# A change to a kernel

A Trainium2 kernel in raw Bass. Each change is traced through the code before it is run; then its result is given, and at the end why.

## The inputs

From the reference program:

~~~python
kernel_name = 'mk_conv_preact_d4_conv_nhwc192_r2_9f517b'
~~~

The reference program's inputs, by name, type and shape:

~~~text
x: float32 [4, 32, 32, 96]
L0_conv_in_proj_weight: float32 [384, 96]
L0_conv_out_proj_weight: float32 [96, 192]
L0_conv_x_proj_weight: float32 [4, 44, 192]
L0_conv_dt_projs_weight: float32 [4, 192, 12]
L0_conv_dt_projs_bias: float32 [4, 192]
L0_conv_A_logs: float32 [768, 16]
L0_conv_Ds: float32 [768]
L0_conv_out_norm_weight: float32 [192]
L0_conv_out_norm_bias: float32 [192]
L2_conv_in_proj_w: float32 [384, 96]
L2_conv_in_proj_b: float32 [384]
L2_conv_conv_w: float32 [192, 1, 3, 3]
L2_conv_conv_b: float32 [192]
L2_conv_x_proj_w: float32 [38, 192]
L2_conv_dt_proj_w: float32 [192, 6]
L2_conv_dt_proj_b: float32 [192]
L2_conv_A_log: float32 [192, 16]
L2_conv_Ds: float32 [192]
L2_conv_ln_g: float32 [192]
L2_conv_ln_b: float32 [192]
L2_conv_out_proj_w: float32 [96, 192]
L2_conv_out_proj_b: float32 [96]
L3_conv_in_proj_weight: float32 [384, 96]
L3_conv_out_proj_weight: float32 [96, 192]
L3_conv_x_proj_weight: float32 [4, 44, 192]
L3_conv_dt_projs_weight: float32 [4, 192, 12]
L3_conv_dt_projs_bias: float32 [4, 192]
L3_conv_A_logs: float32 [768, 16]
L3_conv_Ds: float32 [768]
L3_conv_out_norm_weight: float32 [192]
L3_conv_out_norm_bias: float32 [192]
~~~

## The kernel

This version passes the check below. Parts that the changes do not touch are left out, as marked.

~~~python
from contextlib import ExitStack, contextmanager
import concourse.bass as bass
from concourse import mybir
F32 = mybir.dt.float32
BF16 = mybir.dt.bfloat16
ALU = mybir.AluOpType
ACT = mybir.ActivationFunctionType
B, H, W, C = 4, 32, 32, 96
L = H * W
DI = 192
NS = 16
HALF = 512
BLK = 64
NBLK = DI // BLK
NP = NS // 2
RING = 3
ROUND = 12582912.0
GN_EPS = 1e-5
def halves():
    return [(i, slice(i * HALF, (i + 1) * HALF)) for i in range(L // HALF)]
@contextmanager
def cleared(nc):
    sems = []
    with ExitStack() as ctx:
        yield ctx, sems
    nc.clear_and_free_semaphores(sems)
    nc.all_engine_barrier()
def group_norm(nc, name, x_cm, g_cm, group_mean):
    with cleared(nc) as (ctx, sems):
        def sb(n, shape):
            return ctx.enter_context(nc.sbuf_tensor(f"{name}_{n}", shape, F32))
        def sem(n):
            sems.append(nc.alloc_semaphore(name=f"{name}_{n}"))
            return sems[-1]
# ... lines 35 to 43 left out
        ps = ctx.enter_context(nc.psum_tensor(f"{name}_ps", [C, 2, HALF], F32))
# ... lines 45 to 51 left out
            def chained(ins):
                done[0] += 1
                ins.then_inc(dve_step, 1)
                dve.wait_ge(dve_step, done[0])
# ... lines 56 to 76 left out
        def _(pe):
            pe.wait_ge(dve_step, n_stats)
            nc.tensor.matmul(ps[:, 0, 0:B], group_mean, mv[:, :, 0], start=True, stop=True).then_inc(means_ready, 1)
            pe.wait_ge(dve_step, n_stats + 4)
            nc.tensor.matmul(ps[:, 1, 0:B], group_mean, spread[:, :], start=True, stop=True).then_inc(vars_ready, 1)
        @block.scalar
        def _(act):
            act.preload_act_table_set("natural_log_exp_and_others")
            act.wait_ge(dve_step, n_stats + 5)
            nc.scalar.activation(logv[:, :], vare[:, :], ACT.Ln).then_inc(logs, 1)
            act.wait_ge(logs, 1)
            nc.scalar.activation(rstd[:, :], logv[:, :], ACT.Exp, scale=-0.5).then_inc(roots, 1)
def motif_layer(nc, x_cm, g_cm, ident, cols):
    with cleared(nc) as (ctx, sems):
        def sb(n, shape=(128, W, C)):
            return ctx.enter_context(nc.sbuf_tensor(f"motif_{n}", list(shape), F32))
        def sem(n):
            sems.append(nc.alloc_semaphore(name=f"motif_{n}"))
            return sems[-1]
        f, below, base, own, right, diag, cross, acc, val, rnd = (
            sb(n) for n in ("f", "below", "base", "own", "right", "diag", "cross", "acc", "val", "rnd"))
        ps = ctx.enter_context(nc.psum_tensor("motif_ps", [128, 8, HALF], F32))
# ... lines 99 to 123 left out
        def _(act):
            for k in range(banks_in):
                a, z = k * per_bank, min((k + 1) * per_bank, W)
                act.wait_ge(turned, k + 1)
                nc.scalar.copy(f[:, a:z, :], ps[:, k % 8, 0:(z - a) * C]).then_inc(f_ready, 1)
        @block.sync
        def _(sp):
            sp.wait_ge(below_ready, 1)
            sp.wait_ge(f_ready, banks_in)
            sp.dma_start(below[0:127, :, :], f[1:128, :, :]).then_inc(below_ready, 16)
        even, odd, mask = cols[:, 0:1], cols[:, 1:2], cols[:, 2:3]
        R, S = H - 2, C - 2
# ... lines 136 to 138 left out
            def chained(ins):
                done[0] += 1
                ins.then_inc(dve_step, 1)
                dve.wait_ge(dve_step, done[0])
            def floored(dst, a, b, rows, chans):
                d, v, r = (t[:, rows, chans] for t in (dst, val, rnd))
                chained(nc.vector.scalar_tensor_tensor(out=v, in0=a, scalar=0.5, in1=b, op0=ALU.mult, op1=ALU.mult))
                chained(nc.vector.tensor_scalar(r, v, ROUND, None, ALU.add))
                chained(nc.vector.tensor_scalar(r, r, ROUND, None, ALU.subtract))
                chained(nc.vector.tensor_tensor(v, r, v, ALU.is_gt))
                chained(nc.vector.tensor_tensor(d, r, v, ALU.subtract))
# ... lines 150 to 175 left out
    def __init__(self, keys):
        self.index = {k: i for i, (k, _) in enumerate(keys)}
        self.buf = dict(keys)
        self.nth, count = {}, [0, 0]
        for k, b in keys:
            self.nth[k] = count[b]
            count[b] += 1
        self.count, self.total = count, len(keys)
def scan_layer(nc, name, x_cm, g_cm, ident, cols_e, hbm, orders, dirs, rank, eps):
    assert orders == dirs == 1
    NJ = -(-dirs * NBLK // 2)
    NT = dirs * NP * NBLK
    RANKS = dirs * rank
    INJECT0 = NBLK + 1
    rows_of = [min(128, dirs * DI - 128 * j) for j in range(NJ)]
    with cleared(nc) as (ctx, sems):
        def sb(n, shape, dt=F32):
            return ctx.enter_context(nc.sbuf_tensor(f"{name}_{n}", shape, dt))
        def sem(n):
            sems.append(nc.alloc_semaphore(name=f"{name}_{n}"))
            return sems[-1]
# ... lines 197 to 211 left out
        pick = sb("pick", [128, 2 * NS, BLK], BF16)
# ... lines 213 to 230 left out
        bc = sb("bc", [128, dirs, L], BF16)
# ... lines 232 to 235 left out
        delta2 = sb("delta2", [128, dirs * NBLK, L])
        du2 = sb("du2", [128, dirs * NBLK, L])
        decay = sb("decay", [128, 2, L])
        inject = sb("inject", [128, 2, L])
        state = sb("state", [128, RING, L])
# ... lines 241 to 244 left out
        y_ps = ctx.enter_context(nc.psum_tensor(f"{name}_y_ps", [128, 3, HALF], F32))
        work0 = ctx.enter_context(nc.psum_tensor(f"{name}_work0", [128, L], F32))
        work1 = ctx.enter_context(nc.psum_tensor(f"{name}_work1", [128, L], F32))
        c_ps = ctx.enter_context(nc.psum_tensor(f"{name}_c_ps", [128, HALF], F32))
# ... lines 249 to 268 left out
        def wait_work(eng, b, key):
            eng.wait_ge(work_ready, b * uses.total + uses.index[key] + 1)
        def free_work(ins, key):
            ins.then_inc(work_free[uses.buf[key]], 1)
        def turn(b, o):
            return b * orders + o
# ... lines 275 to 294 left out
        def _(pe):
            pe.wait_ge(weights, 16 * len(loads))
            pe.wait_ge(set_up, n_setup)
            with pe.Fori(0, B) as b:
                def claim(key):
                    k = uses.buf[key]
                    pe.wait_ge(work_free[k], b * uses.count[k] + uses.nth[key] + 1)
                    return work[k]
                def product(key, rows, parts):
                    dst = claim(key)
                    for i, s in halves():
                        for n, (lhs, rhs) in enumerate(parts):
                            m = nc.tensor.matmul(dst[0:rows, s], lhs, rhs(i, s), start=(n == 0),
                                                 stop=(n == len(parts) - 1))
                    m.then_inc(work_ready, 1)
                def g_half(o):
                    img = g_cm[:, bass.ts(b, L)]
                    if o == 0:
                        return lambda i, s: img[:, s]
                    turned = img.rearrange("p (h w) -> p w h", w=W)
                    return lambda i, s: turned[:, i * (W // 2):(i + 1) * (W // 2), :]
                for o in range(orders):
# ... lines 317 to 342 left out
                    def spread_b(g, d, p):
                        G = it * dirs * NP + g
                        pe.wait_ge(bc_ready, it * dirs + d + 1)
                        pe.wait_ge(injected, (G - 1) * NBLK + INJECT0)
                        for i, s in halves():
                            m = nc.tensor.matmul(work[g % 2][:, s], pick[:, 2 * p:2 * p + 2, :], bc[:, d, s],
                                                 start=True, stop=True)
                        m.then_inc(b_ready, 1)
                    def spread_c(g, d, p):
                        G = it * dirs * NP + g
                        for i, s in halves():
                            pe.wait_ge(c_copied, G * 2 + i + 1)
                            nc.tensor.matmul(c_ps[:, :], pick[:, NS + 2 * p:NS + 2 * p + 2, :], bc[:, d, s],
                                             start=True, stop=True).then_inc(c_ready, 1)
                    def sum_states(t, c):
                        pe.wait_ge(multiplied, it * NT + t + 1 + RING + 1)
                        for i, s in halves():
                            src = read[:, t % RING, s]
                            if c < 2:
                                lhs = fold[:, BLK * (1 - c):BLK * (1 - c) + 128]
                                m = nc.tensor.matmul(y_ps[:, i, :], lhs, src, start=False, stop=(t == NT - 2))
                            else:
                                m = nc.tensor.matmul(y_ps[i * BLK:(i + 1) * BLK, 2, :], fold[:, BLK:2 * BLK], src,
                                                     start=False, stop=(t == NT - 1), skip_group_check=True)
                        m.then_inc(y_added, 1)
# ... lines 368 to 393 left out
        def _(act):
# ... lines 395 to 401 left out
            with act.Fori(0, B) as b:
                for o in range(orders):
# ... lines 404 to 456 left out
                    def copy_c(g):
                        G = it * dirs * NP + g
                        act.wait_ge(multiplied, G * NBLK + 1)
                        for i, s in halves():
                            act.wait_ge(c_ready, G * 2 + i + 1)
                            nc.scalar.copy(c_rows[:, g % 2, s], c_ps[:, :]).then_inc(c_copied, 1)
# ... lines 463 to 493 left out
        def _(pool):
            with pool.Fori(0, B) as b:
                for o in range(orders):
                    it = turn(b, o)
                    for t in range(NT):
                        g = t // NBLK
                        pool.wait_ge(scanned, it * NT + t + 1 + RING)
                        if t % NBLK == 0:
                            pool.wait_ge(c_copied, (it * dirs * NP + g) * 2 + 2 + 1)
                        pool.wait_ge(y_added, it * NT + t + 1)
                        nc.gpsimd.tensor_tensor(read[:, t % RING, :], state[:, t % RING, :], c_rows[:, g % 2, :],
                                                ALU.mult).then_inc(multiplied, 1)
        @block.vector
        def _(dve):
# ... lines 508 to 512 left out
            def setup(ins):
                n[0] += 1
                ins.then_inc(set_up, 1)
# ... lines 516 to 538 left out
            with dve.Fori(0, B) as b:
                for o in range(orders):
# ... lines 541 to 566 left out
                    for j in range(NJ):
# ... lines 568 to 578 left out
                        nc.vector.tensor_tensor(du[0:r, j, :], dl, u[0:r, j, :], ALU.mult).then_inc(sp_step, 1)
                    def inject_tile(t):
                        T, (d, p, c) = it * NT + t, tiles[t]
                        if p == 0 and c == 0:
                            dve.wait_ge(du2_in[d], (it + 1) * 16 * 2 * NBLK)
                        if c == 0:
                            dve.wait_ge(b_ready, it * dirs * NP + t // NBLK + 1)
                        dve.wait_ge(scanned, T - 1 + RING)
                        nc.vector.tensor_tensor(inject[:, t % 2, :], du2[:, d * NBLK + c, :], work[p % 2][:, :],
                                                ALU.mult).then_inc(injected, 1)
                    inject_tile(0)
                    for t, (d, p, c) in enumerate(tiles):
                        T = it * NT + t
                        if t + 1 < NT:
                            inject_tile(t + 1)
                        dve.wait_ge(injected, T + 1 + INJECT0)
                        dve.wait_ge(decay_ready, T + 1)
                        dve.wait_ge(multiplied, T + 2)
                        way = slice(None, None, 1 if d == 0 else -1)
                        nc.vector.tensor_tensor_scan(state[:, t % RING, way], decay[:, t % 2, way],
                                                     inject[:, t % 2, way], 0.0, ALU.mult, ALU.add).then_inc(scanned, 1)
                dve.wait_ge(y_out, 3 * orders * (b + 1))
                dve.sem_inc(y_summed, 1)
# ... lines 602 to 616 left out
                key = ("out", 0, 0)
                wait_work(dve, b, key)
                xs = x_cm[:, bass.ts(b, L)]
                nc.vector.scalar_tensor_tensor(out=xs, in0=work[uses.buf[key]][0:C, :], scalar=out_bias[:, 0:1],
                                               in1=xs, op0=ALU.add, op1=ALU.add).then_inc(x_added, 1)
                dve.wait_ge(x_added, b + 1)
                dve.sem_inc(work_free[uses.buf[key]], 1)
TURN_TILES = 2 * NP * NBLK
GROUPS = 2 * NP
DECAYS, STATES, READS = 2, 2, 3
LAG = 3
FINISH = {("z", 0): (1, 2), ("mean", 0): (4, 5), ("z", 1): (7, 8), ("var", 0): (10, 11), ("out", 0): (28, 29)}
PREPARE = [{("u", 0): (13, 14), ("u", 1): (16, 17), ("u", 2): (19, 20), ("bc", 0): (22, 23), ("bc", 1): (25, 26),
            ("dt", 0): (31, 32), ("dt", 1): (34, 35), ("dt", 2): (37, 38)},
           {("u", 0): (4, 5), ("u", 1): (7, 8), ("bc", 0): (10, 11), ("bc", 1): (16, 17), ("dt", 0): (19, 20),
            ("u", 2): (22, 23), ("dt", 1): (28, 29), ("dt", 2): (37, 38)}]
ACT_FINISH = {("square", 0): 10, ("square", 1): 11, ("silu", 0): 12, ("rstd", 0): 15, ("affine", 0): 18,
              ("affine", 1): 19}
ACT_PREPARE = [{("hi", 0): 27, ("mid", 0): 28, ("hi", 1): 30, ("mid", 1): 33, ("exp", 0): 36, ("one", 0): 36,
# ... lines 636 to 640 left out
DVE_FINISH = {("join", 0): 3, ("join", 1): 4, ("centre", 0): 8, ("centre", 1): 9, ("scale", 0): 16, ("scale", 1): 17,
              ("gate", 0): 20, ("gate", 1): 20, ("residual", 0): 34}
DVE_PREPARE = [{("rest", 0): 27, ("lo", 0): 29, ("rest", 1): 30, ("lo", 1): 33, ("fix", 0): 38, ("part", 0): 38,
# ... lines 644 to 648 left out
POOL_PREPARE = [{("delta", 0): 38, ("delta", 1): 41, ("delta", 2): 45},
                {("delta", 0): 36, ("delta", 1): 39, ("delta", 2): 45}]
FINISH_STEPS = {"square", "silu", "rstd", "affine", "join", "centre", "scale", "gate", "residual"}
def steps_at(t, turn, prepare, finish={}):
    table = {**(finish if turn.finish else {}), **prepare[turn.r]}
    return [key for key, at in table.items() if at == t]
def side_uses(r, finish):
    table = {**(FINISH if finish else {}), **PREPARE[r]}
    return sorted((t, key, i) for key, ts in table.items() for i, t in enumerate(ts))
class BankUses:
    def __init__(self):
        self.head = {(key, i): n for n, (_, key, i) in enumerate(side_uses(0, False))}
        self.n_head = len(self.head) + 2
        self.body = {}
        for first in (True, False):
            n, table = 0, {}
            for r in range(2):
                sides = side_uses(r, r == 0 and not first)
                for t in range(TURN_TILES):
                    if t % NBLK == 0:
                        for i in range(2):
                            table[r, "C", t // NBLK + 1, i] = n
                            n += 1
                    for at, key, i in sides:
                        if at == t:
                            table[r, key, i] = n
                            n += 1
            self.body[first] = (table, n)
    def base(self, b, first):
        if first:
            return self.n_head
        return b * self.body[False][1] + (self.n_head + self.body[True][1] - self.body[False][1])
def cross_scan_layer(nc, name, x_cm, g_cm, ident, cols_e, hbm, rank, eps):
    DIRS, NT, RANKS = 2, TURN_TILES, 32 + rank
    NJ = DIRS * NBLK // 2
    bank = BankUses()
    with cleared(nc) as (ctx, sems):
        def sb(n, shape, dt=F32):
            return ctx.enter_context(nc.sbuf_tensor(f"{name}_{n}", shape, dt))
        def sem(n):
            sems.append(nc.alloc_semaphore(name=f"{name}_{n}"))
            return sems[-1]
# ... lines 691 to 703 left out
        pick = sb("pick", [128, 2 * NS, BLK], BF16)
# ... lines 705 to 708 left out
                 (dt_bias, "dt_bias"), (a_neg, "a_logs"), (skip_w, "skip"), (norm_w, "norm"), (w_o_a, "w_o_a"), (w_o_b, "w_o_b")]
        u = sb("u", [128, NJ, L])
        bc = sb("bc", [128, 2, DIRS, L], BF16)
        t_e, t_l, t_r, t_w = (sb(n, [128, L]) for n in ("t_e", "t_l", "t_r", "t_w"))
        delta = sb("delta", [128, NJ, L])
        du_01 = sb("du_01", [128, NJ - 1, L])
        du = [du_01[:, 0, :], du_01[:, 1, :], u[:, NJ - 1, :]]
        delta2 = sb("delta2", [128, DIRS * NBLK, L])
        du2 = sb("du2", [128, DIRS * NBLK, L])
        decay = sb("decay", [128, DECAYS, L])
        state = sb("state", [128, STATES, L])
        inject = sb("inject", [128, 2, L])
        read = sb("read", [128, READS, L])
        c_rows = sb("c_rows", [128, 2, L])
        y_a = sb("y_a", [128, L])
        y_b_ranks = sb("y_b_ranks", [BLK + RANKS, L])
        y_b, ranks = y_b_ranks[0:BLK, :], y_b_ranks[BLK:BLK + RANKS, :]
        e_of = [t_e, t_r, t_e]
        raw_of = [t_w, t_l]
        y_ps = ctx.enter_context(nc.psum_tensor(f"{name}_y_ps", [128, 3, HALF], F32))
        b_ps = [ctx.enter_context(nc.psum_tensor(f"{name}_b_ps{k}", [128, L], F32)) for k in range(2)]
        side_ps = ctx.enter_context(nc.psum_tensor(f"{name}_side_ps", [128, HALF], F32))
        y_flat = y_ps[:, 0:2, :].rearrange("p a n -> p (a n)")
        (weights, set_up, consts, ranked, side_ready, side_free, bc_hi, bc_rest, bc_mid, bc_ready, sp_abs, sp_exp, sp_one,
         sp_log, sp_part, sp_delta, sp_du, decay_ready, scanned, injected, b_ready, multiplied, y_added, y_free, y_out,
         joined, centred, squared, logged, rooted, scaled, affine, silued, gated, x_added) = (
            sem(s) for s in (
                "weights", "set_up", "consts", "ranked", "side_ready", "side_free", "bc_hi", "bc_rest", "bc_mid", "bc_ready",
                "sp_abs", "sp_exp", "sp_one", "sp_log", "sp_part", "sp_delta", "sp_du", "decay_ready", "scanned", "injected",
                "b_ready", "multiplied", "y_added", "y_free", "y_out", "joined", "centred", "squared", "logged",
                "rooted", "scaled", "affine", "silued", "gated", "x_added"))
        delta2_in = [sem(f"delta2_in{d}") for d in range(DIRS)]
        du2_in = [sem(f"du2_in{d}") for d in range(DIRS)]
        PER_DIR = 16 * 2 * NBLK
        MULT0, SCAN0, SUM0, INJECT0 = STATES + 2, DECAYS, READS, NBLK + 1
        class Turn:
            def __init__(self, b, r, first):
                self.b, self.r, self.first = b, r, first
                self.number = b * 2 + r
                self.finish = r == 0 and not first
                self.table, self.base = bank.body[first][0], bank.base(b, first)
                self.next = self.number + 1
                self.next_image = b if r == 0 else ((b + 1) % B)
                self.next_order = 1 - r
                self.done_image = b - 1 if self.finish else None
            def use(self, *key):
                return self.table[(self.r, *key)] + self.base
        class Head:
            next, next_image, next_order, done_image, finish = 0, 0, 0, None, False
            def use(self, key, i):
                return bank.head[key, i]
        class Tail:
            done_image, finish = B - 1, True
            base = bank.base(B, False)
            def use(self, key, i):
                order = [(k, h) for _, k, h in side_uses(0, True) if k in FINISH]
                return self.base + order.index((key, i))
        def over_turns(eng, turn):
            for r in range(2):
                turn(Turn(0, r, True))
            with eng.Fori(1, B) as b:
                for r in range(2):
                    turn(Turn(b, r, False))
        def wait_side(eng, n):
            eng.wait_ge(side_free, n + 2)
# ... lines 774 to 777 left out
        def _(sp):
            for t, key in loads:
                sp.dma_start(t[tuple(slice(None) for _ in t.shape)], hbm[key]).then_inc(weights, 16)
            def copy_blocks(n, q):
                j, half = q // 2, q % 2
                rows = slice(half * BLK, half * BLK + BLK)
                sp.wait_ge(sp_delta, n * NJ + j + 1)
                sp.wait_ge(sp_du, n * NJ + j + 1)
                for side in range(2):
                    to = slice(side * BLK, side * BLK + BLK)
                    sp.dma_start(delta2[to, q, :], delta[rows, j, :]).then_inc(delta2_in[q // NBLK], 16)
                    sp.dma_start(du2[to, q, :], du[j][rows, :]).then_inc(du2_in[q // NBLK], 16)
            def copies(n, running):
                if running:
                    sp.wait_ge(y_added, n * NT - NT // 2 + SUM0)
                for q in range(NBLK):
                    copy_blocks(n, q)
                sp.wait_ge(y_added, n * NT + SUM0)
                for q in range(NBLK, 2 * NBLK):
                    copy_blocks(n, q)
# ... lines 798 to 803 left out
        def _(pe):
            pe.wait_ge(weights, 16 * len(loads))
            pe.wait_ge(set_up, n_setup)
            def g_half(image, order, i):
                img = g_cm[:, bass.ts(image, L)]
                if order == 0:
                    return img[:, i * HALF:(i + 1) * HALF]
                return img.rearrange("p (h w) -> p w h", w=W)[:, i * (W // 2):(i + 1) * (W // 2), :]
            def side(turn, key, i):
                kind, j = key
                n, s = turn.use(key, i), slice(i * HALF, (i + 1) * HALF)
                if kind == "u":
                    o = turn.next_order
                    rows, parts = 128, [(w_u[:, j * 128:(j + 1) * 128], g_half(turn.next_image, o, i))]
                elif kind == "bc":
                    k = turn.next_order * 2 + j
                    wait_side(pe, turn.use(("u", 1), 1))
                    rows, parts = 128, [(w_bc_a[:, k, :], u[:, 0, s]), (w_bc_b[:, k, :], u[0:BLK, 1, s])]
                elif kind == "dt":
                    pe.wait_ge(ranked, turn.next * 4 + 4)
                    rows, parts = 128, [(w_dt[:, turn.next_order, j * 128:(j + 1) * 128], ranks[:, s])]
                elif kind == "z":
                    rows, parts = 128, [(w_z[:, j * 128:(j + 1) * 128], g_half(turn.done_image, 0, i))]
                elif kind == "mean":
                    pe.wait_ge(joined, 2 * turn.done_image + 2)
                    rows, parts = 128, [(mean_w[:, :], y_a[:, s]), (mean_w[0:BLK, :], y_b[:, s])]
                elif kind == "var":
                    pe.wait_ge(squared, 2 * turn.done_image + 2)
                    rows, parts = 128, [(mean_w[:, :], t_e[:, s]), (mean_w[0:BLK, :], t_r[0:BLK, s])]
                else:
                    pe.wait_ge(gated, 2 * turn.done_image + 2)
                    rows, parts = C, [(w_o_a[:, :], y_a[:, s]), (w_o_b[:, :], y_b[:, s])]
                pe.wait_ge(side_free, n + 1)
                for k, (lhs, rhs) in enumerate(parts):
                    m = nc.tensor.matmul(side_ps[0:rows, :], lhs, rhs, start=(k == 0), stop=(k == len(parts) - 1))
                m.then_inc(side_ready, 1)
            def spread_b(number, order, g):
                d, p = g // NP, g % NP
                pe.wait_ge(bc_ready, number * 2 + d + 1)
                pe.wait_ge(injected, (number * GROUPS + g - 1) * NBLK + INJECT0)
                for i, s in halves():
                    m = nc.tensor.matmul(b_ps[g % 2][:, s], pick[:, 2 * p:2 * p + 2, :], bc[:, order, d, s],
                                         start=True, stop=True)
                m.then_inc(b_ready, 1)
            def spread_c(number, order, g, use):
                d, p = g // NP, g % NP
                pe.wait_ge(bc_ready, number * 2 + d + 1)
                for i, s in halves():
                    pe.wait_ge(side_free, use + i + 1)
                    nc.tensor.matmul(side_ps[:, :], pick[:, NS + 2 * p:NS + 2 * p + 2, :], bc[:, order, d, s],
                                     start=True, stop=True).then_inc(side_ready, 1)
            def turn_of(turn):
                o, number = turn.r, turn.number
                sides = side_uses(turn.r, turn.finish)
                for t, (d, p, c) in enumerate(tiles):
                    if c == 0:
                        def ahead(n):
                            g = t // NBLK + n
                            return (number, o, g) if g < GROUPS else (turn.next, turn.next_order, g - GROUPS)
                        spread_b(*ahead(2))
                        spread_c(*ahead(1), turn.use("C", t // NBLK + 1, 0))
                    for at, key, i in sides:
                        if at == t:
                            side(turn, key, i)
                    if t == 0:
                        pe.wait_ge(y_free, number + 1)
                    pe.wait_ge(multiplied, number * NT + t + 1 + MULT0)
                    for i, s in halves():
                        src = read[:, t % READS, s]
                        if c < 2:
                            lhs = fold[:, BLK * (1 - c):BLK * (1 - c) + 128]
                            m = nc.tensor.matmul(y_ps[:, i, :], lhs, src, start=(t == 0), stop=(t == NT - 2))
                        else:
                            m = nc.tensor.matmul(y_ps[i * BLK:(i + 1) * BLK, 2, :], fold[:, BLK:2 * BLK], src,
                                                 start=(t == 2), stop=(t == NT - 1), skip_group_check=True)
                    m.then_inc(y_added, 1)
                    if t == 3:
                        for i, s in halves():
                            nc.tensor.matmul(y_ps[:, i, :], skip_diag[:, o, 0, :], u[:, 0, s], start=False, stop=False)
                    if t == 6:
                        for i, s in halves():
                            nc.tensor.matmul(y_ps[i * BLK:(i + 1) * BLK, 2, :], skip_diag[0:BLK, o, 1, 0:BLK],
                                             u[0:BLK, 1, s], start=False, stop=False, skip_group_check=True)
            for _, key, i in side_uses(0, False):
                side(Head(), key, i)
            spread_b(0, 0, 0)
            spread_b(0, 0, 1)
            spread_c(0, 0, 0, bank.n_head - 2)
            over_turns(pe, turn_of)
            for _, key, i in side_uses(0, True):
                if key in FINISH:
                    side(Tail(), key, i)
        @block.scalar
        def _(act):
            act.preload_act_table_set("natural_log_exp_and_others")
            act.wait_ge(weights, 16 * len(loads))
            nc.scalar.activation(a_neg[:, :, :, :], a_neg[:, :, :, :], ACT.Exp).then_inc(consts, 1)
            act.wait_ge(consts, 1)
            nc.scalar.mul(a_neg[:, :, :, :], a_neg[:, :, :, :], -1.0).then_inc(consts, 1)
            act.wait_ge(consts, 2)
            act.wait_ge(set_up, n_setup)
            def take(turn, key, i):
# ... lines 906 to 908 left out
                if kind == "u":
                    if j == 2 and not isinstance(turn, Head):
                        act.wait_ge(du2_in[1], turn.next * PER_DIR)
                    ins = nc.scalar.copy(u[:, j, s], side_ps[:, :])
                elif kind == "bc":
# ... lines 914 to 917 left out
                elif kind == "dt":
                    bias = dt_bias[:, turn.next_order, j:j + 1]
                    if not isinstance(turn, Head):
                        for d in range(DIRS):
                            act.wait_ge(delta2_in[d], turn.next * PER_DIR)
                        act.wait_ge(sp_delta, turn.next * NJ)
                        act.wait_ge(sp_du, turn.next * NJ)
                    if j == 1 and turn.finish:
                        act.wait_ge(x_added, turn.done_image + 1)
                    if j == 2:
                        act.wait_ge(sp_delta, turn.next * NJ + 1)
                    nc.scalar.activation(e_of[j][:, s], side_ps[:, :], ACT.Abs, bias=bias).then_inc(sp_abs, 1)
                    ins = nc.scalar.activation(delta[:, j, s], side_ps[:, :], ACT.Relu, bias=bias)
# ... lines 931 to 938 left out
                else:
                    if not isinstance(turn, Tail):
                        act.wait_ge(sp_delta, turn.next * NJ)
                    ins = nc.scalar.copy(t_r[0:C, s], side_ps[0:C, :])
                ins.then_inc(side_free, 1)
            def step(turn, kind, j):
                if kind in FINISH_STEPS:
                    done = turn.done_image
                if kind == "square":
                    act.wait_ge(centred, 2 * done + 2)
                    if j == 0:
                        nc.scalar.activation(t_e[:, :], y_a[:, :], ACT.Square).then_inc(squared, 1)
                    else:
                        nc.scalar.activation(t_r[0:BLK, :], y_b[:, :], ACT.Square).then_inc(squared, 1)
                elif kind == "silu":
                    wait_side(act, turn.use(("z", 1), 1))
                    nc.scalar.activation(t_w[:, :], t_w[:, :], ACT.Silu).then_inc(silued, 1)
                    nc.scalar.activation(t_l[0:BLK, :], t_l[0:BLK, :], ACT.Silu).then_inc(silued, 1)
                    act.preload_act_table_set("natural_log_exp_and_others")
                elif kind == "rstd":
                    wait_side(act, turn.use(("var", 0), 1))
                    nc.scalar.activation(t_e[:, :], t_e[:, :], ACT.Exp, scale=-0.5).then_inc(rooted, 1)
                elif kind == "affine":
                    act.wait_ge(scaled, 2 * done + 2)
                    y, r = ((y_a, 128), (y_b, BLK))[j]
                    nc.scalar.activation(y[:, :], y[:, :], ACT.Identity, bias=norm_w[0:r, 1, j:j + 1],
                                         scale=norm_w[0:r, 0, j:j + 1]).then_inc(affine, 1)
                elif kind == "hi":
                    wait_side(act, turn.use(("bc", j), 1))
                    nc.scalar.copy(bc[:, turn.next_order, j, :], raw_of[j][:, :]).then_inc(bc_hi, 1)
                elif kind == "mid":
                    act.wait_ge(bc_rest, turn.next * 2 + j + 1)
                    nc.scalar.copy(bc[BLK:128, turn.next_order, j, :], raw_of[j][BLK:128, :]).then_inc(bc_mid, 1)
                elif kind == "exp":
                    act.wait_ge(sp_abs, (turn.next * NJ + j) * 2 + 2)
                    nc.scalar.activation(e_of[j][:, :], e_of[j][:, :], ACT.Exp, scale=-1.0).then_inc(sp_exp, 1)
                elif kind == "one":
                    n = turn.next * NJ + j
                    act.wait_ge(sp_exp, n + 1)
                    act.wait_ge(bc_ready, turn.next * 2 + 2)
                    if j > 0:
                        act.wait_ge(sp_part, n * 2)
                    nc.scalar.activation(t_w[:, :], e_of[j][:, :], ACT.Identity, bias=1.0).then_inc(sp_one, 1)
                else:
                    act.wait_ge(sp_one, turn.next * NJ + j + 1)
                    nc.scalar.activation(t_l[:, :], t_w[:, :], ACT.Ln).then_inc(sp_log, 1)
            def take_y(number, order):
                act.wait_ge(y_added, (number + 1) * NT + SUM0)
                to_a, to_b = (y_a, y_b) if order == 0 else (t_e, t_l)
                if order == 1:
                    act.wait_ge(sp_delta, (number + 2) * NJ)
                    act.wait_ge(sp_part, (number + 2) * 2 * NJ)
                nc.scalar.copy(to_a[:, :], y_flat).then_inc(y_out, 1)
                for i, s in halves():
                    nc.scalar.copy(to_b[0:BLK, s], y_ps[i * BLK:(i + 1) * BLK, 2, :]).then_inc(y_out, 1)
                act.wait_ge(y_out, 3 * (number + 1))
                act.sem_inc(y_free, 1)
            def copy_c(G, slot, use):
                act.wait_ge(multiplied, (G - 1) * NBLK + MULT0)
                for i, s in halves():
                    act.wait_ge(side_ready, use + i + 1)
                    nc.scalar.copy(c_rows[:, slot, s], side_ps[:, :]).then_inc(side_free, 1)
            def turn_of(turn):
                o, number = turn.r, turn.number
                sides = side_uses(turn.r, turn.finish)
                for t, (d, p, c) in enumerate(tiles):
                    if p == 0 and c == 0:
                        act.wait_ge(delta2_in[d], (number + 1) * PER_DIR)
                    act.wait_ge(scanned, number * NT + t - DECAYS + 1 + SCAN0)
                    nc.scalar.activation(decay[:, t % DECAYS, :], delta2[:, d * NBLK + c, :], ACT.Exp,
                                         scale=a_neg[:, o * 2 + d, c, p:p + 1]).then_inc(decay_ready, 1)
                    for at, key, i in sides:
                        if at == t - LAG:
                            take(turn, key, i)
                    if c == 0:
                        g = t // NBLK
                        if g > 0:
                            use = turn.use("C", g, 0)
                        else:
                            use = turn.base - 2 if o == 0 else bank.body[turn.first][0][0, "C", GROUPS, 0] + turn.base
                        copy_c(number * GROUPS + g, g % 2, use)
                    if t == 2 and not (turn.first and o == 0):
                        take_y(number - 1, 1 - o)
                    for kind, j in steps_at(t, turn, ACT_PREPARE, ACT_FINISH):
                        step(turn, kind, j)
# ... lines 1024 to 1048 left out
        def _(pool):
            def step(turn, kind, j):
                pool.wait_ge(sp_part, (turn.next * NJ + j) * 2 + 2)
                nc.gpsimd.tensor_tensor(delta[:, j, :], delta[:, j, :], e_of[j][:, :], ALU.subtract).then_inc(sp_delta, 1)
            def turn_of(turn):
                number = turn.number
                for t in range(NT):
                    g = t // NBLK
                    pool.wait_ge(scanned, number * NT + t + 1 + SCAN0)
                    if t % NBLK == 0:
                        if g > 0:
                            use = turn.use("C", g, 1)
                        else:
                            use = turn.base - 1 if turn.r == 0 else (
                                bank.body[turn.first][0][0, "C", GROUPS, 1] + turn.base)
                        wait_side(pool, use)
                    pool.wait_ge(y_added, number * NT + t - READS + 1 + SUM0)
                    nc.gpsimd.tensor_tensor(read[:, t % READS, :], state[:, t % STATES, :], c_rows[:, g % 2, :],
                                            ALU.mult).then_inc(multiplied, 1)
                    for kind, j in steps_at(t, turn, POOL_PREPARE):
                        step(turn, kind, j)
# ... lines 1070 to 1073 left out
        def _(dve):
# ... lines 1075 to 1079 left out
            def setup(ins):
                n[0] += 1
                ins.then_inc(set_up, 1)
# ... lines 1083 to 1099 left out
            assert n[0] == n_setup
            def step(turn, kind, j):
                if kind in FINISH_STEPS:
                    done = turn.done_image
                    y, t_of, r = ((y_a, (t_e, t_r, t_w), 128), (y_b, (t_l, t_r, t_l), BLK))[j]
                if kind == "join":
                    dve.wait_ge(y_out, 6 * done + 6)
                    dst = y[:, :].rearrange("p (h w) -> p w h", w=W)
                    nc.vector.tensor_tensor(dst, dst, t_of[0][0:r, :].rearrange("p (w h) -> p w h", h=H),
                                            ALU.add).then_inc(joined, 1)
                elif kind == "centre":
                    wait_side(dve, turn.use(("mean", 0), 1))
                    nc.vector.tensor_tensor(y[:, :], y[:, :], t_r[0:r, :], ALU.subtract).then_inc(centred, 1)
                elif kind == "scale":
                    dve.wait_ge(rooted, done + 1)
                    nc.vector.tensor_tensor(y[:, :], y[:, :], t_e[0:r, :], ALU.mult).then_inc(scaled, 1)
                elif kind == "gate":
                    dve.wait_ge(affine, 2 * done + 2)
                    dve.wait_ge(silued, 2 * done + 2)
                    nc.vector.tensor_tensor(y[:, :], y[:, :], t_of[2][0:r, :], ALU.mult).then_inc(gated, 1)
                elif kind == "residual":
                    wait_side(dve, turn.use(("out", 0), 1))
                    xs = x_cm[:, bass.ts(done, L)]
                    nc.vector.tensor_tensor(xs, xs, t_r[0:C, :], ALU.add).then_inc(x_added, 1)
                elif kind == "rest":
                    dve.wait_ge(bc_hi, turn.next * 2 + j + 1)
                    raw = raw_of[j][BLK:128, :]
                    nc.vector.tensor_tensor(raw, raw, bc[BLK:128, turn.next_order, j, :],
                                            ALU.subtract).then_inc(bc_rest, 1)
                elif kind == "lo":
                    dve.wait_ge(bc_mid, turn.next * 2 + j + 1)
                    low = bc[96:128, turn.next_order, j, :]
                    nc.vector.tensor_tensor(low, raw_of[j][96:128, :], low, ALU.subtract).then_inc(bc_ready, 1)
                elif kind == "fix":
                    dve.wait_ge(sp_log, turn.next * NJ + j + 1)
                    nc.vector.scalar_tensor_tensor(out=t_w[:, :], in0=t_w[:, :], scalar=1.0, in1=t_l[:, :],
                                                   op0=ALU.subtract, op1=ALU.subtract).then_inc(sp_part, 1)
                elif kind == "du":
                    if not isinstance(turn, Head):
                        for d in range(DIRS):
                            dve.wait_ge(du2_in[d], turn.next * PER_DIR)
                    dve.wait_ge(sp_delta, turn.next * NJ + j + 1)
                    nc.vector.tensor_tensor(du[j], delta[:, j, :], u[:, j, :], ALU.mult).then_inc(sp_du, 1)
                else:
                    dve.wait_ge(sp_part, (turn.next * NJ + j) * 2 + 1)
                    nc.vector.scalar_tensor_tensor(out=e_of[j][:, :], in0=t_w[:, :], scalar=0.0, in1=e_of[j][:, :],
                                                   op0=ALU.max, op1=ALU.subtract).then_inc(sp_part, 1)
            def inject_tile(number, t):
                T, (d, p, c) = number * NT + t, tiles[t]
                if p == 0 and c == 0:
                    dve.wait_ge(du2_in[d], (number + 1) * PER_DIR)
                if c == 0:
                    dve.wait_ge(b_ready, number * GROUPS + t // NBLK + 1)
                dve.wait_ge(scanned, T - 1 + SCAN0)
                nc.vector.tensor_tensor(inject[:, t % 2, :], du2[:, d * NBLK + c, :], b_ps[p % 2][:, :],
                                        ALU.mult).then_inc(injected, 1)
            def turn_of(turn):
                number = turn.number
                for t, (d, p, c) in enumerate(tiles):
                    T = number * NT + t
                    inject_tile(number + (t + 1) // NT, (t + 1) % NT)
                    dve.wait_ge(injected, T + 1 + INJECT0)
                    dve.wait_ge(decay_ready, T + 1)
                    dve.wait_ge(multiplied, T - STATES + 1 + MULT0)
                    way = slice(None, None, 1 if d == 0 else -1)
                    nc.vector.tensor_tensor_scan(state[:, t % STATES, way], decay[:, t % DECAYS, way],
                                                 inject[:, t % 2, way], 0.0, ALU.mult, ALU.add).then_inc(scanned, 1)
                    for kind, j in steps_at(t, turn, DVE_PREPARE, DVE_FINISH):
                        step(turn, kind, j)
            for j in range(DIRS):
                step(Head(), "rest", j)
                step(Head(), "lo", j)
            for j in range(NJ):
                step(Head(), "fix", j)
                step(Head(), "part", j)
            for j in range(NJ):
                step(Head(), "du", j)
            inject_tile(0, 0)
            over_turns(dve, turn_of)
            for kind in ("join", "centre", "scale", "gate"):
                for j in range(2):
                    step(Tail(), kind, j)
            step(Tail(), "residual", 0)
def network(nc, hbm, out):
    with ExitStack() as ctx:
        def sb(n, shape):
            return ctx.enter_context(nc.sbuf_tensor(n, shape, F32))
# ... lines 1187 to 1192 left out
        loaded = ctx.enter_context(nc.semaphore("loaded"))
        stored = ctx.enter_context(nc.semaphore("stored"))
        with nc.Block() as block:
            @block.sync
            def _(sp):
                sp.dma_start(x_cm[:, :], hbm["x"]).then_inc(loaded, 16)
                sp.dma_start(ident[:, :], hbm["ident"]).then_inc(loaded, 16)
                sp.dma_start(group_mean[:, :], hbm["group_mean"]).then_inc(loaded, 16)
                sp.dma_start(state_cols[:, :], hbm["state_cols"]).then_inc(loaded, 16)
                sp.dma_start(row_cols[:, :], hbm["row_cols"]).then_inc(loaded, 16)
                sp.wait_ge(loaded, 5 * 16)
        def ssm(n, orders, dirs, rank, conv, eps):
            weights = {k[3:]: v for k, v in hbm.items() if k.startswith(n + "_")}
            group_norm(nc, f"{n}_gn", x_cm[:, :], g_cm[:, :], group_mean[:, :])
            if conv:
                scan_layer(nc, n, x_cm, g_cm, ident[:, :], state_cols, weights, orders, dirs, rank, eps)
            else:
                cross_scan_layer(nc, n, x_cm, g_cm, ident[:, :], state_cols, weights, rank, eps)
# ... lines 1211 to 1217 left out
            def _(sp):
                sp.dma_start(out, x_cm[:, :]).then_inc(stored, 16)
                sp.wait_ge(stored, 16)
def _ssm_arrays(np, n, in_w, out_w, xp, dtw, dtb, a_logs, ds, norm_w, norm_b, orders, dirs):
# ... lines 1222 to 1225 left out
    def tiles(v):
        r = np.zeros((256,), np.float32)
        r[:DI] = v
        return r.reshape(2, 128).T
    wt = in_w.T
    r = {"w_u": np.concatenate([wt[:, :DI], wt[:, :DI]], 1), "w_z": np.concatenate([wt[:, DI:], wt[:, DI:DI + BLK]], 1)}
    bc = np.stack([np.tile(xp[k, rank:].T, (1, 4)) for k in flat], 1)
# ... lines 1233 to 1254 left out
def kernel(**inputs):
# ... lines 1256 to 1283 left out
    hbm = {k[3:]: nc.dram_tensor(k, a.shape, mybir.dt.from_np(a.dtype), kind="ExternalInput").ap()
           for k, a in arrays.items()}
    out = nc.dram_tensor("out_y", [C, B * L], F32, kind="ExternalOutput").ap()
# ... lines 1287 to 1290 left out
~~~

## The check

Each version is built for the chip and then run in the instruction-level simulator with its race detector on. The run must end, and the outputs must be finite and agree with the reference within bounds. A version can fail by a data race, a semaphore race, a deadlock, NaN or inf, wrong values, a read of memory that it has not written, or a refusal by the build. The simulator fills memory that was never written with NaN and refuses most reads of bytes that still belong to an earlier tile. The race detector takes semaphore waits and drains, with what follows from them, as order. Queue order serves between TensorE's matmuls and transposes, except in the row-tile case below; on another engine it does not order a compute instruction's write after an earlier compute instruction's read, whatever the distance. It also counts as data races, when nothing orders them, two engines on one PSUM bank and 32-partition quadrant, reads included; two matmuls from different row tiles of one tiling mode into one bank and quadrant; and two Pool instructions in which different Q7 cores both read or both write the same 16 partitions, the cores being counted from each operand's start partition. A wait on an engine's compute instruction covers its earlier compute instructions. Most reads of SBUF or PSUM bytes last written under another tensor's name are refused, padding included.

## Change 1, to the kernel above

~~~diff
--- before.py
+++ after.py
@@ -623,7 +623,7 @@
                 dve.sem_inc(work_free[uses.buf[key]], 1)
 TURN_TILES = 2 * NP * NBLK
 GROUPS = 2 * NP
-DECAYS, STATES, READS = 2, 2, 3
+SCAN0, STATES, READS = 2, 2, 3
 LAG = 3
 FINISH = {("z", 0): (1, 2), ("mean", 0): (4, 5), ("z", 1): (7, 8), ("var", 0): (10, 11), ("out", 0): (28, 29)}
 PREPARE = [{("u", 0): (13, 14), ("u", 1): (16, 17), ("u", 2): (19, 20), ("bc", 0): (22, 23), ("bc", 1): (25, 26),
@@ -715,7 +715,6 @@
         du = [du_01[:, 0, :], du_01[:, 1, :], u[:, NJ - 1, :]]
         delta2 = sb("delta2", [128, DIRS * NBLK, L])
         du2 = sb("du2", [128, DIRS * NBLK, L])
-        decay = sb("decay", [128, DECAYS, L])
         state = sb("state", [128, STATES, L])
         inject = sb("inject", [128, 2, L])
         read = sb("read", [128, READS, L])
@@ -726,7 +725,8 @@
         e_of = [t_e, t_r, t_e]
         raw_of = [t_w, t_l]
         y_ps = ctx.enter_context(nc.psum_tensor(f"{name}_y_ps", [128, 3, HALF], F32))
-        b_ps = [ctx.enter_context(nc.psum_tensor(f"{name}_b_ps{k}", [128, L], F32)) for k in range(2)]
+        b_ps = ctx.enter_context(nc.psum_tensor(f"{name}_b_ps", [128, L], F32))
+        decay_ps = ctx.enter_context(nc.psum_tensor(f"{name}_decay_ps", [128, L], F32))
         side_ps = ctx.enter_context(nc.psum_tensor(f"{name}_side_ps", [128, HALF], F32))
         y_flat = y_ps[:, 0:2, :].rearrange("p a n -> p (a n)")
         (weights, set_up, consts, ranked, side_ready, side_free, bc_hi, bc_rest, bc_mid, bc_ready, sp_abs, sp_exp, sp_one,
@@ -740,7 +740,7 @@
         delta2_in = [sem(f"delta2_in{d}") for d in range(DIRS)]
         du2_in = [sem(f"du2_in{d}") for d in range(DIRS)]
         PER_DIR = 16 * 2 * NBLK
-        MULT0, SCAN0, SUM0, INJECT0 = STATES + 2, DECAYS, READS, NBLK + 1
+        MULT0, SUM0, INJECT0 = STATES + 2, READS, NBLK + 1
         class Turn:
             def __init__(self, b, r, first):
                 self.b, self.r, self.first = b, r, first
@@ -840,9 +840,9 @@
             def spread_b(number, order, g):
                 d, p = g // NP, g % NP
                 pe.wait_ge(bc_ready, number * 2 + d + 1)
-                pe.wait_ge(injected, (number * GROUPS + g - 1) * NBLK + INJECT0)
+                pe.wait_ge(injected, (number * GROUPS + g) * NBLK + INJECT0)
                 for i, s in halves():
-                    m = nc.tensor.matmul(b_ps[g % 2][:, s], pick[:, 2 * p:2 * p + 2, :], bc[:, order, d, s],
+                    m = nc.tensor.matmul(b_ps[:, s], pick[:, 2 * p:2 * p + 2, :], bc[:, order, d, s],
                                          start=True, stop=True)
                 m.then_inc(b_ready, 1)
             def spread_c(number, order, g, use):
@@ -856,12 +856,12 @@
                 o, number = turn.r, turn.number
                 sides = side_uses(turn.r, turn.finish)
                 for t, (d, p, c) in enumerate(tiles):
+                    g = t // NBLK + 1
+                    ahead = (number, o, g) if g < GROUPS else (turn.next, turn.next_order, 0)
                     if c == 0:
-                        def ahead(n):
-                            g = t // NBLK + n
-                            return (number, o, g) if g < GROUPS else (turn.next, turn.next_order, g - GROUPS)
-                        spread_b(*ahead(2))
-                        spread_c(*ahead(1), turn.use("C", t // NBLK + 1, 0))
+                        spread_c(*ahead, turn.use("C", g, 0))
+                    if c == 1:
+                        spread_b(*ahead)
                     for at, key, i in sides:
                         if at == t:
                             side(turn, key, i)
@@ -887,7 +887,6 @@
             for _, key, i in side_uses(0, False):
                 side(Head(), key, i)
             spread_b(0, 0, 0)
-            spread_b(0, 0, 1)
             spread_c(0, 0, 0, bank.n_head - 2)
             over_turns(pe, turn_of)
             for _, key, i in side_uses(0, True):
@@ -1004,8 +1003,8 @@
                 for t, (d, p, c) in enumerate(tiles):
                     if p == 0 and c == 0:
                         act.wait_ge(delta2_in[d], (number + 1) * PER_DIR)
-                    act.wait_ge(scanned, number * NT + t - DECAYS + 1 + SCAN0)
-                    nc.scalar.activation(decay[:, t % DECAYS, :], delta2[:, d * NBLK + c, :], ACT.Exp,
+                    act.wait_ge(scanned, number * NT + t + SCAN0)
+                    nc.scalar.activation(decay_ps[:, :], delta2[:, d * NBLK + c, :], ACT.Exp,
                                          scale=a_neg[:, o * 2 + d, c, p:p + 1]).then_inc(decay_ready, 1)
                     for at, key, i in sides:
                         if at == t - LAG:
@@ -1151,21 +1150,24 @@
                 if c == 0:
                     dve.wait_ge(b_ready, number * GROUPS + t // NBLK + 1)
                 dve.wait_ge(scanned, T - 1 + SCAN0)
-                nc.vector.tensor_tensor(inject[:, t % 2, :], du2[:, d * NBLK + c, :], b_ps[p % 2][:, :],
+                nc.vector.tensor_tensor(inject[:, t % 2, :], du2[:, d * NBLK + c, :], b_ps[:, :],
                                         ALU.mult).then_inc(injected, 1)
             def turn_of(turn):
                 number = turn.number
                 for t, (d, p, c) in enumerate(tiles):
                     T = number * NT + t
-                    inject_tile(number + (t + 1) // NT, (t + 1) % NT)
+                    inject_tile(number, t)
+                    if t > 0:
+                        for kind, j in steps_at(t - 1, turn, DVE_PREPARE, DVE_FINISH):
+                            step(turn, kind, j)
                     dve.wait_ge(injected, T + 1 + INJECT0)
                     dve.wait_ge(decay_ready, T + 1)
                     dve.wait_ge(multiplied, T - STATES + 1 + MULT0)
                     way = slice(None, None, 1 if d == 0 else -1)
-                    nc.vector.tensor_tensor_scan(state[:, t % STATES, way], decay[:, t % DECAYS, way],
+                    nc.vector.tensor_tensor_scan(state[:, t % STATES, way], decay_ps[:, way],
                                                  inject[:, t % 2, way], 0.0, ALU.mult, ALU.add).then_inc(scanned, 1)
-                    for kind, j in steps_at(t, turn, DVE_PREPARE, DVE_FINISH):
-                        step(turn, kind, j)
+                for kind, j in steps_at(NT - 1, turn, DVE_PREPARE, DVE_FINISH):
+                    step(turn, kind, j)
             for j in range(DIRS):
                 step(Head(), "rest", j)
                 step(Head(), "lo", j)
@@ -1174,7 +1176,6 @@
                 step(Head(), "part", j)
             for j in range(NJ):
                 step(Head(), "du", j)
-            inject_tile(0, 0)
             over_turns(dve, turn_of)
             for kind in ("join", "centre", "scale", "gate"):
                 for j in range(2):
~~~

### Trace

1. Hunks in order.
 - `DECAYS` goes and `SCAN0` becomes a module constant of 2.
 - The SBUF tensor `decay` is removed.
 - `b_ps` shrinks from two [128, L] PSUM tensors to one, and `decay_ps` [128, L] is new.
 - `SCAN0` leaves the local tuple.
 - `spread_b` waits for NBLK more `injected` and writes the single `b_ps`.
 - PE `turn_of` issues `spread_c` at c==0 and `spread_b` one group ahead at c==1. The head loses `spread_b(0, 0, 1)`.
 - ACT writes `decay_ps` after `scanned` at `number*NT + t + SCAN0`.
 - DVE injects tile t in iteration t, runs the steps of t-1 before scan t, and runs the steps of NT-1 after the loop. The head's `inject_tile(0, 0)` is removed.

2. Space and names. PSUM was 3 + 2 + 2 + 1 = 8 banks (`y_ps`, two `b_ps`, `side_ps`). It is now 3 + 2 + 2 + 1 again. SBUF shrinks by 8 KiB per partition. `SCAN0` resolves globally inside `cross_scan_layer`. The base increment of `scanned` is in left-out setup lines, and the value 2 is unchanged. No printed line still names `DECAYS`.

3. Operand legality. ACT writes fp32 into `decay_ps`, and the Trainium skill's PSUM page allows a ScalarE write of a 4-byte dtype. The scan takes `decay_ps[:, way]` from PSUM and `inject` from SBUF. The same page limits a VectorE instruction to one PSUM tensor input, and there is exactly one. `inject_tile` likewise has one, `b_ps`. Each `decay_ps` tile is written whole by ACT before the scan reads it.

4. Is `decay_ps` exclusive? Counts below are net of the bases. Decay T waits for T scans, so scans 0..T-1 have finished. Scan T waits `decay_ready` at T+1. At T=0 ACT writes, then the scan reads. At T=24 the write follows scan 23. At T=47 the same holds, and the next turn's t=0 needs 48 scans. ACT and DVE never hold those banks together.

5. Is `b_ps` exclusive? For global group G, `spread_b` waits `injected` at 3G + INJECT0, so tiles 0..3G-1 are injected. G=0 needs 0, G=1 needs 3, G=15 needs 45, and the next turn's group 0 needs 48. `inject_tile` at c==0 waits `b_ready` at G+1, and c==1 and c==2 follow on the same queue after that wait. PE writes and DVE reads alternate. `inject[:, t % 2]` still waits for T-1 scans, which covers tile T-2, its former user.

6. Can the new PE wait close a cycle? At t=3g+1 PE waits for inject 3g+2. That follows scan 3g+1, which needs 3g multiplies (tiles up to 3g-1). Tile 3g-1 needs `y_added` for tiles up to 3g-4, and PE has already summed through 3g. Inject 3g+2 needs no new `b_ready`. No cycle here.

7. A harder case: the second half of `spread_c` at PE t=3g waits until ACT frees the first half, in `copy_c` at ACT t=3g+3. Does ACT reach it? Decay 3g+3 now needs scan 3g+2, where the old code needed only scan 3g+1. Scan 3g+2 needs the multiply of tile 3g, which needs sums through 3g-3; PE has summed through 3g-1. Group g's `b_ps` was filled at PE t=3g-2. So ACT arrives. With g=15, PE t=45 waits for the next turn's ACT t=0, which needs scan 47, hence multiply 45 and sums through 42. That also holds. The final turn's drain on ACT is in left-out lines.

8. Inject 3g+3 now needs PE t=3g+1, hence ACT's `copy_c` at 3g+3. DVE steps of time 3g+2 come after that inject. Could an ACT step at 3g+2 wait on a DVE step of 3g+2? That would be a cycle.
 - `square` at 10 and 11 waits for `centre` at 8 and 9. Centre 8 sits after inject 9, which needs ACT 9, before square.
 - `affine` at 18 waits for `scale` 17, which sits after inject 18. That needs ACT's `copy_c` at 18, and `copy_c` precedes `step` in the ACT body.
 - `mid` at 28 waits for `rest` 27, and `mid` at 33 waits for `rest` 30. Neither is of that class.
 - `one` 0 at 36 waits for `lo` 33.
 - `fix` and `part` 0 at 38 come after inject 39, hence ACT 39. An ACT `one` 1 placed at 38 would cycle, but `dt` 1 is only taken at ACT 37 and 38, and the remaining ACT table entries are left out. No printed entry forms the cycle.

9. Takes precede `copy_c` within an ACT tile. A side at a PE time divisible by 3 would be issued after `spread_c` yet taken before `copy_c`. The printed times 1, 2, 4, 5, 7, 8, 10, 11, 13, 14 up to 37, 38 contain no multiple of 3. A take waiting on a late DVE step: `dt` 1 on ACT 37 waits `x_added` from `residual` 34, after inject 35. `dt` 2 on ACT 40 waits for Pool's delta of 38, which needs `part` 38 and so inject 39, supplied once ACT 39 copies C.

10. DVE steps waiting on ACT. A step s lies before scan s+1, and ACT can reach t=s+1 by then. `join` 3 and 4 need `take_y` at ACT 2. `centre` 8 needs the take at ACT 8. `scale` 16 needs `rstd` 15. `gate` 20 needs `affine` 19. `rest` 27 needs `hi` 27. `lo` 29 needs `mid` 28. `lo` 33 needs `mid` 33. `residual` 34 needs the take at 32. All are within the bound.

11. PE sides that wait on steps. `var` at PE 10 waits for `square` 11, so for scan 10, whose b group 3 was spread at t=7. `var` 11 waits for ACT 13 and so scan 12. Group 4 is spread at t=10 ahead of the side call, so inject 12 can run. Turn start: PE t=0 waits `y_free` from `take_y` at ACT 2, which needs scans 0 and 1 of the new turn. Those need the previous turn's multiplies and group 0, spread at t=46.

12. Do moved steps lose an order? Steps keep their order among themselves and use no `state`, `inject`, `b_ps` or `decay_ps`. Scan t still follows the steps of t-1, so waits on `scanned` cover as many steps at Pool and more at ACT. `spread_c` keeps its own `bc_ready` and `side_free` waits. At a turn's end the steps of 47 precede the next inject 0, which waits `du2_in[0]`; that order only helps the copies. The removed last inject left no printed waiter.

13. Weighing. The riskiest new access is ACT's overwrite of the single `decay_ps`, closed by `act.wait_ge(scanned, number * NT + t + SCAN0)`. The riskiest wait is the c==1 `spread_b` against `copy_c`, closed in steps 6 to 8. The residual doubt is a left-out ACT table entry at a time of 2 mod 3. The forecast is a pass, with deadlock as the next likeliest outcome.

Verdict before the run: it passes the check (chance of passing: 80 in 100).

### Result

The version passed the check. It also gave the right result on a Trainium2 chip.

## Why change 1 passed

A near version deadlocked:

~~~text
DeadlockException: Deadlock detected!
simulate(): machine quiescent with 8 timeline(s) still parked — deadlock:
  Core 0: DVE waits for PE, PE waits for ACT, ACT waits for DVE.
  The program has branches, so an instruction said to be still to come may never run.
  Core 0: DVE is stuck at I-5673 (EventSemaphore, just before kernel.py:1153): L0_b_ready (Sem122) is 1 and must be >= 2. PE I-487 (Matmult, kernel.py:845) would add 1, but comes 6 instructions after I-479, where PE is stuck; 63 more instructions would add to it.
[cut]
~~~

From that version to this one:

~~~diff
--- before.py
+++ after.py
@@ -1157,5 +1157,8 @@
                 for t, (d, p, c) in enumerate(tiles):
                     T = number * NT + t
-                    inject_tile(number + (t + 1) // NT, (t + 1) % NT)
+                    inject_tile(number, t)
+                    if t > 0:
+                        for kind, j in steps_at(t - 1, turn, DVE_PREPARE, DVE_FINISH):
+                            step(turn, kind, j)
                     dve.wait_ge(injected, T + 1 + INJECT0)
                     dve.wait_ge(decay_ready, T + 1)
@@ -1164,6 +1167,6 @@
                     nc.vector.tensor_tensor_scan(state[:, t % STATES, way], decay_ps[:, way],
                                                  inject[:, t % 2, way], 0.0, ALU.mult, ALU.add).then_inc(scanned, 1)
-                    for kind, j in steps_at(t, turn, DVE_PREPARE, DVE_FINISH):
-                        step(turn, kind, j)
+                for kind, j in steps_at(NT - 1, turn, DVE_PREPARE, DVE_FINISH):
+                    step(turn, kind, j)
             for j in range(DIRS):
                 step(Head(), "rest", j)
@@ -1174,5 +1177,4 @@
             for j in range(NJ):
                 step(Head(), "du", j)
-            inject_tile(0, 0)
             over_turns(dve, turn_of)
             for kind in ("join", "centre", "scale", "gate"):
~~~

The place most likely to break is the DVE order at a group boundary. With one `b_ps`, PE issues `spread_b(*ahead)` for group g+1 at t=3g+1. That comes after `spread_c` at t=3g, whose second half waits for the first to be freed by `copy_c` at ACT t=3g+3. ACT gets there only after `act.wait_ge(scanned, number * NT + t + SCAN0)`, so after scan 3g+2.

The line that keeps this right is `inject_tile(number, t)`: inject 3g+3 follows scan 3g+2, so the scan never waits for the next group's B.

The near version injected t+1 before scan t. At t=2, inject 3 waits for `b_ready` 2, and the message shows DVE stuck at 1. PE's `spread_b` matmul comes 6 instructions after I-479, where PE is stuck; that is likely the second-half `side_free` wait of `spread_c`, which the message does not name. ACT, at decay 3, likely waits for scan 2, which stands behind inject 3. This is the DVE, PE, ACT cycle the message names.

The deciding rule comes from the code: each queue is held at a wait in its own order. The old kernel had two `b_ps` and spread two groups ahead, so injecting early was safe there.

The trace in hindsight. The forecast was right. Steps 7 and 8 decided it: step 7 shows that ACT reaches `copy_c` at 3g+3 after scan 3g+2, and step 8 states that "Inject 3g+3 now needs PE t=3g+1, hence ACT's `copy_c` at 3g+3". Together these are the near version's cycle, opened by injecting after the scan, though no step names that moved order as the guard. Step 2 rested on left-out setup lines for the base of `scanned`, and steps 8 and 10 on left-out ACT and DVE table entries. The result settles the open doubt about an ACT entry at a time of 2 mod 3, and the base of `scanned`.

To carry over. When a double buffer becomes single and its refill moves later on one queue, list for each engine what stands ahead of the refill, and check that the consumer's wait for it comes after the work that the refilling side itself waits for.
